# A change to a kernel

A Trainium2 kernel in raw Bass. Each change is traced through the code before it is run; then its result is given, and at the end why.

## The inputs

From the reference program:

~~~python
kernel_name = 'mk_pixart_seq_d2_seqx_r4_7b0447'
~~~

The reference program's inputs, by name, type and shape:

~~~text
x: float32 [8, 112, 256]
ctx_1024: float32 [8, 375, 256]
cond_1024: float32 [8, 256]
L0_xcond_Wq: float32 [256, 256]
L0_xcond_bq: float32 [256]
L0_xcond_Wkv: float32 [256, 512]
L0_xcond_bkv: float32 [512]
L0_xcond_Wp: float32 [256, 256]
L0_xcond_bp: float32 [256]
L0_xcond_Wss_q: float32 [256, 512]
L0_xcond_bss_q: float32 [512]
L0_xcond_Wss_kv: float32 [256, 512]
L0_xcond_bss_kv: float32 [512]
L1_xcond_ada_w: float32 [256, 1536]
L1_xcond_ada_b: float32 [1536]
L1_xcond_qkv_w: float32 [256, 768]
L1_xcond_qkv_b: float32 [768]
L1_xcond_self_o_w: float32 [256, 256]
L1_xcond_self_o_b: float32 [256]
L1_xcond_norm2_g: float32 [256]
L1_xcond_norm2_b: float32 [256]
L1_xcond_q_w: float32 [256, 256]
L1_xcond_q_b: float32 [256]
L1_xcond_kv_w: float32 [256, 512]
L1_xcond_kv_b: float32 [512]
L1_xcond_cross_o_w: float32 [256, 256]
L1_xcond_cross_o_b: float32 [256]
L1_xcond_mlp_w1: float32 [256, 1024]
L1_xcond_mlp_b1: float32 [1024]
L1_xcond_mlp_w2: float32 [1024, 256]
L1_xcond_mlp_b2: float32 [256]
~~~

## The kernel

This version passes the check below. Parts that the changes do not touch are left out, as marked.

~~~python
from contextlib import ExitStack
import numpy as np
import concourse.bass as bass
from concourse import mybir
F32 = mybir.dt.float32
BF16 = mybir.dt.bfloat16
ALU = mybir.AluOpType
ACT = mybir.ActivationFunctionType
AX_X = mybir.AxisListType.X
P = 128
B, T, L, C = 8, 112, 375, 256
H, D = 16, 16
CH = C // P
# ... lines 14 to 16 left out
NT = len(KEYS)
PAIRS = B // 2
SCALE = float(D) ** -0.5
# ... lines 20 to 23 left out
QUAD = 4
DEEP = NTERM * D
AUG = DEEP + 3
MODS = [("q_scale", 1.0), ("q_bias", 0.0), ("kv_scale", 1.0), ("kv_bias", 0.0),
        ("shift_msa", 0.0), ("scale_msa", 1.0), ("shift_mlp", 0.0), ("scale_mlp", 1.0)]
def wait(eng, sem, count):
    if isinstance(count, int) and count <= 0:
        return
    eng.wait_ge(sem, count)
def wait_all(eng, pairs):
# ... lines 34 to 41 stand in the diff
    def take(self, shape, dt=F32):
        words = int(np.prod(shape[1:])) * (2 if dt == BF16 else 4) // 4
        view = self.space[0:shape[0], self.at:self.at + words]
# ... lines 45 to 51 left out
class Semaphores:
    def __init__(self, nc):
        self.nc, self.all = nc, []
# ... lines 55 to 64 left out
def allocate(nc, ctx, dram):
    sh = Shared()
    def sb(name, shape, dt=F32):
        return ctx.enter_context(nc.sbuf_tensor(name, shape, dt))
    sh.dram = dram
    sh.bank = [ctx.enter_context(nc.psum_tensor(f"bank{i}", [P, 512], F32)) for i in range(8)]
    sh.ident = sb("ident", [P, P])
    sh.ident_bf = sb("ident_bf", [P, P], BF16)
    sh.x = sb("x_tokens", [T, B, C])
    sh.ctx = sb("ctx_tokens", [P, B, NT, C])
    sh.ctx_mean = sb("ctx_mean", [P, B, NT])
    sh.ctx_rstd = sb("ctx_rstd", [P, B, NT])
    sh.zero = sb("zero", [P, L])
    sh.silu_t = sb("silu_t", [P, CH, B])
    sh.mod = sb("mod", [P, len(MODS), CH, B])
    gates = [sb(f"gate{g}", [P, B * C]) for g in range(2)]
    sh.gate_space = gates
    sh.gate = [g[0:T, :].rearrange("t (b c) -> t b c", c=C) for g in gates]
    sh.wq0 = sb("wq0", [P, CH, C])
    sh.wkv0 = sb("wkv0", [P, CH, 2 * C])
    sh.wo0 = sb("wo0", [P, CH, C])
    sh.wqkv1 = sb("wqkv1", [P, CH, 3 * C])
    sh.wo1 = sb("wo1", [P, CH, C])
    sh.wq2 = sb("wq2", [P, CH, C])
    sh.wkv2 = sb("wkv2", [P, CH, 2 * C])
    sh.wo2 = sb("wo2", [P, CH, C])
    sh.bcol = sb("bias_columns", [P, 9, CH])
    sh.bhid = sb("bias_hidden", [P, HID // P])
    sh.brow = sb("bias_rows", [P, 7, C])
    sh.q_all = sb("q_stack_all", [AUG, H, WIDE], BF16)
    k_space = sb("k_stack_all", [P, H, WIDE], BF16)
    sh.k_all = k_space[0:AUG]
    mod_w = k_space[:, :, :].rearrange("p h n -> p (h n)").bitcast(F32)
    sh.wss = mod_w[:, 0:CH * 4 * C].rearrange("p (k n) -> p k n", k=CH)
    sh.ctx_t = [mod_w[:, i * CH * L:(i + 1) * CH * L].rearrange("p (c n) -> p c n", c=CH) for i in range(4)]
    at = 4 * CH * L
    sh.w1 = mod_w[:, at:at + CH * HID].rearrange("p (k n) -> p k n", k=CH)
    sh.w2 = mod_w[:, at + CH * HID:at + 2 * CH * HID].rearrange("p (k n) -> p k n", n=C)
    sh.wada = mod_w[:, at:at + CH * 6 * C].rearrange("p (k n) -> p k n", k=CH)
    sh.v_space = sb("v_all", [P, B * H * (D + 1)])
    sh.v_all = sh.v_space[0:T, :].rearrange("t (b h e) -> t b h e", b=B, h=H)
    sh.k_space = sb("k_stack", [P, 2 * H * NT * P // 2])
    stack = Room(sh.k_space)
    sh.k_st = [stack.take([AUG, H, NT * P], BF16) for i in range(2)]
    sh.v_sb = [sb(f"v_tokens{i}", [P, NT, H, D + 1]) for i in range(2)]
# ... lines 110 to 112 left out
def load(nc, sh, ctx, sems, ins):
    def sb(name, shape, dt=F32):
        return ctx.enter_context(nc.sbuf_tensor(name, shape, dt))
    cond, e, den, sig, silu = (sb(n, [B, C]) for n in ("cond", "cond_exp", "cond_den", "cond_sig", "cond_silu"))
    stats = sb("ctx_stats", [P, B, NT, 6])
    mv = sb("ctx_mv", [P, B, NT, 2])
    veps = sb("ctx_veps", [P, B, NT])
    half = sb("ctx_half", [P, B, NT])
    bmod = sb("bmod0", [P, 4, CH])
    cond_in, ctx_zero, zeroed, ident_set, half_set = (
        sems.new(n) for n in ("cond_in", "ctx_zero", "zeroed", "ident_set", "half_set"))
    exp_done, silu_step, silu_ready, silu_t_psum, silu_t_ready, mod_psum = (
        sems.new(n) for n in ("exp_done", "silu_step", "silu_ready", "silu_t_psum", "silu_t_ready", "mod_psum"))
    stats_done, aggr_done, veps_done = (sems.new(n) for n in ("stats_done", "aggr_done", "veps_done"))
    sh.mod_in = sems.new("mod_in")
    sh.x_in = sems.new("x_in")
    sh.wq_in = sems.new("wq_in")
    sh.ctx_in = sems.new("ctx_in")
    sh.w_in = sems.new("w_in")
    sh.late_in = sems.new("late_in")
    sh.mod_done = sems.new("mod_done")
    sh.ctx_stats_done = sems.new("ctx_stats_done")
    sh.consts_done = sems.new("consts_done")
# ... lines 136 to 176 left out
    def gpsimd_late(pool):
        for s in range(2):
            pool.memset(sh.v_sb[s][:, :, :, D:D + 1], 1.0).then_inc(sh.consts_done, 1)
        pool.memset(sh.zero[:, :], 0.0).then_inc(sh.consts_done, 1)
        pool.memset(sh.q_all[:, :, B * T:], 0.0).then_inc(sh.consts_done, 1)
        pool.wait_ge(half_set, 1)
        pool.wait_ge(veps_done, 1)
        pool.tensor_tensor(sh.ctx_rstd[:, :, :], veps[:, :, :], half[:, :, :], ALU.pow).then_inc(sh.ctx_stats_done, 1)
# ... lines 185 to 197 left out
    def vector_mod(dve):
        dve.wait_ge(mod_psum, 1)
        mp = sh.bank[7][:, 0:4 * CH * B].rearrange("p (m k b) -> p m k b", k=CH, b=B)
        for m in range(4):
            for k in range(CH):
                dve.tensor_scalar(sh.mod[:, m, k, :], mp[:, m, k, :], bmod[:, m, k:k + 1], MODS[m][1], ALU.add, ALU.add).then_inc(sh.mod_done, 1)
    def vector_late(dve):
        dve.memset(sh.bank[4][:, :], 0.0).then_inc(sh.consts_done, 1)
        dve.wait_ge(sh.ctx_in, 16 * NT)
        for b in range(B):
            for t in range(NT):
                dve.bn_stats(stats[:, b, t, :], sh.ctx[:, b, t, :]).then_inc(stats_done, 1)
        dve.wait_ge(stats_done, B * NT)
        for b in range(B):
            for t in range(NT):
                dve.bn_aggr(mv[:, b, t, :], stats[:, b, t, :]).then_inc(aggr_done, 1)
        dve.wait_ge(aggr_done, B * NT)
        dve.tensor_scalar(veps[:, :, :], mv[:, :, :, 1], 1e-5, None, ALU.add).then_inc(veps_done, 1)
        dve.tensor_copy(sh.ctx_mean[:, :, :], mv[:, :, :, 0]).then_inc(sh.ctx_stats_done, 1)
    def tensor(pe):
        pe.wait_ge(silu_ready, 1)
        pe.wait_ge(ident_set, 2)
        for k in range(CH):
            last = pe.transpose(sh.bank[6][:, k * B:(k + 1) * B], silu[:, k * P:(k + 1) * P], sh.ident[0:B, 0:B])
        last.then_inc(silu_t_psum, 1)
        pe.wait_ge(silu_t_ready, 1)
        pe.wait_ge(sh.mod_in, 16 * 6)
        for m in range(4):
            for k in range(CH):
                o = (m * CH + k) * B
                for kk in range(CH):
# ... lines 229 to 236 stand in the diff
    bmod = sb("bmod1", [P, 4, CH])
    bgate = sb("bgate", [B, 2, C])
    gates = sb("gates", [B, 2, C])
    bias_in, mod_psum, gate_psum, gates_ready, gate_dram = (
        sems.new(n) for n in ("ada_bias_in", "ada_mod_psum", "gate_psum", "gates_ready", "gate_dram"))
    sh.gate_in = sems.new("gate_in")
    sh.mod1_done = sems.new("mod1_done")
# ... lines 244 to 246 left out
    def sync(sp):
# ... lines 248 to 252 left out
        sp.wait_ge(gates_ready, 2)
        sp.dma_start(sh.dram["gate"], gates[:, :, :]).then_inc(gate_dram, 16)
        sp.wait_ge(gate_dram, 16)
        for g in range(2):
            sp.dma_start(sh.gate[g], sh.dram["gate"][:, g, :].partition_broadcast(T)).then_inc(sh.gate_in, 16)
    def vector(dve):
        dve.wait_ge(bias_in, 16 * 6)
        dve.wait_ge(mod_psum, 1)
        mp = sh.bank[6][:, 0:4 * CH * B].rearrange("p (m k b) -> p m k b", k=CH, b=B)
        for m in range(4):
            for k in range(CH):
                dve.tensor_scalar(sh.mod[:, 4 + m, k, :], mp[:, m, k, :], bmod[:, m, k:k + 1], MODS[4 + m][1], ALU.add, ALU.add).then_inc(sh.mod1_done, 1)
        dve.wait_ge(gate_psum, 1)
        for g in range(2):
            dve.tensor_tensor(gates[:, g, :], sh.bank[7][0:B, g * C:(g + 1) * C], bgate[:, g, :], ALU.add).then_inc(gates_ready, 1)
    def tensor(pe):
        for m in range(4):
            for k in range(CH):
                o = (m * CH + k) * B
                for kk in range(CH):
                    last = pe.matmul(sh.bank[6][:, o:o + B], sh.wada[:, kk, part_at[m] + k * P:part_at[m] + (k + 1) * P],
                                     sh.silu_t[:, kk, :], start=kk == 0, stop=kk == CH - 1)
        last.then_inc(mod_psum, 1)
        for g in range(2):
            for kk in range(CH):
# ... lines 278 to 284 stand in the diff
    def sb(n, shape, dt=F32):
        return ctx.enter_context(nc.sbuf_tensor(f"{name}_{n}", shape, dt))
    def sem(n):
        return sems.new(f"{name}_{n}")
    stats, mv = sb("stats", [T, B, 6]), sb("mv", [T, B, 2])
    veps, half, rstd = (sb(n, [T, B]) for n in ("veps", "half", "rstd"))
# ... lines 291 to 293 left out
    xn = place("xn", [T, B, C])
    xt = [place(f"xt{i}", [P, CH, N4]) for i in range(QUADS)]
# ... lines 296 to 301 left out
    half_set, qb_set, stats_done, aggr_done, veps_done, rstd_done, xn_done = (
        sem(n) for n in ("half_set", "qb_set", "stats_done", "aggr_done", "veps_done", "rstd_done", "xn_done"))
    xt_psum, xt_done, proj_psum, v_psum, full_done, v_done, split = (
        sem(n) for n in ("xt_psum", "xt_done", "proj_psum", "v_psum", "full_done", "v_done", "split"))
    written = sem("written")
    stacked = [sem(f"stacked{i}") for i in range(QUADS)]
    all_of = {"q": sh.q_all, "k": sh.k_all}
    banks_of = {"q": sh.bank[2:4], "k": sh.bank[4:6]}
    bias_col = {"q": qb, "k": sh.bcol[:, 3, :]}
    terms = {"q": TERMS_Q, "k": TERMS_K}
    def vector_norm(dve, first=()):
        wait_all(dve, first)
        for b in range(B):
            if b in (0, QUAD) and name == "p0":
                dve.wait_ge(sh.x_in, 32)
            dve.bn_stats(stats[:, b, :], sh.x[:, b, :]).then_inc(stats_done, 1)
        dve.wait_ge(stats_done, B)
        for b in range(B):
            dve.bn_aggr(mv[:, b, :], stats[:, b, :]).then_inc(aggr_done, 1)
        dve.wait_ge(aggr_done, B)
        dve.tensor_scalar(veps[:, :], mv[:, :, 1], eps, None, ALU.add).then_inc(veps_done, 1)
        dve.tensor_scalar(qb[:, :], bq, SCALE, None, ALU.mult).then_inc(qb_set, 1)
        dve.wait_ge(rstd_done, 1)
        for b in range(B):
            dve.tensor_scalar(xn[:, b, :], sh.x[:, b, :], mv[:, b, 0:1], rstd[:, b:b + 1],
                              ALU.subtract, ALU.mult).then_inc(xn_done, 1)
# ... lines 328 to 371 left out
    def tensor(pe):
        for i in range(QUADS):
# ... lines 374 to 382 left out
            for n, k in enumerate(kinds):
                for m in range(CH):
                    wait(pe, full_done, CH * (NK * (i - 1) + n) + m + 1)
                    for c in range(CH):
                        last = pe.matmul(banks_of[k][m][:, 0:N4], wq[:, c, n * C + m * P:n * C + (m + 1) * P], xt[i][:, c, :],
                                         start=c == 0, stop=c == CH - 1)
                    last.then_inc(proj_psum, 1)
            if qkv:
                if i == 0:
                    wait_all(pe, v_first)
                for j in range(0, QUAD, 2):
                    wait(pe, v_done, 2 * (i - 1) + j // 2 + 1)
                    for jj in (j, j + 1):
                        for c in range(CH):
                            last = pe.matmul(sh.bank[6 + j // 2][0:T, (jj - j) * C:(jj - j + 1) * C], xt[i][:, c, jj * T:(jj + 1) * T],
                                             wq[:, c, 2 * C:3 * C], start=c == 0, stop=c == CH - 1)
                    last.then_inc(v_psum, 1)
    def sync(sp):
        for i in range(QUADS):
            for n, k in enumerate(kinds):
# ... lines 403 to 406 left out
                sp.wait_ge(written, 16 * (at + 1))
                if k == "k" and i == 0:
                    wait_all(sp, k_first)
# ... lines 410 to 416 stand in the diff
def attend(nc, sh, ctx, sems, name, cross, ln, wkv, bk, bv_row, wo, bo_row, gate, stacks, first):
    keys = KEYS if cross else [T]
    nt = len(keys)
# ... lines 420 to 429 left out
    def sb(n, shape, dt=F32):
        return ctx.enter_context(nc.sbuf_tensor(f"{name}_{n}", shape, dt))
    def sem(n):
        return sems.new(f"{name}_{n}")
    score, score_t, pv, cx, ta, tb = [sh.bank[0], sh.bank[1]], [sh.bank[2], sh.bank[3]], sh.bank[4], sh.bank[5], sh.bank[6], sh.bank[7]
# ... lines 435 to 445 left out
        xn = sb("xn", [P, NT, C])
        ct, kf, kr = sh.ctx_t[0:2], sh.ctx_t[2], sh.ctx_t[3]
        kp = sb("kp", [P, 3, CH, L], BF16)
    xn_done, fill_psum, fill_read, split = (sem(n) for n in ("xn_done", "fill_psum", "fill_read", "split"))
    k_written = [sem(f"k_written{c}") for c in range(CH)]
    stacked = [[sem(f"stacked{s}{c}") for c in range(CH)] for s in range(2)]
# ... lines 452 to 454 left out
    nparts_set, pad_set = sem("nparts_set"), sem("pad_set")
    nm_in = [sem(f"nm_in{s}") for s in range(2)]
    st_psum, exp_done, pv_psum, pv_read = (sem(n) for n in ("st_psum", "exp_done", "pv_psum", "pv_read"))
    tail1, rden_done, on_done, tail2, ot_done, tail3, fin, base_done, bog_done, gated_done = (
        sem(n) for n in ("tail1", "rden_done", "on_done", "tail2", "ot_done", "tail3", "fin", "base_done", "bog_done", "gated_done"))
# ... lines 460 to 473 left out
    def pe_fill(pe, slot, k, par):
        n = fill_no(slot, k)
        wait(pe, fill_read, n)
        c_t = ct[par] if k < 4 else ct[1 - par]
        if k < 2:
            if k == 0:
                wait(pe, xn_done, NT * (slot + 3))
            for t, rows in enumerate(keys):
                ins_ = pe.transpose(cx[:, t * P:t * P + rows], xn[0:rows, t, k * P:(k + 1) * P], sh.ident[0:rows, 0:rows])
        elif k < 4:
            m = k - 2
            for c in range(CH):
                ins_ = pe.matmul(cx[:, 0:L], wkv[:, c, m * P:(m + 1) * P], c_t[:, c, :], start=c == 0, stop=c == CH - 1)
        else:
            for t in ((0, 1) if k == 4 else (2,)):
                rows = keys[t]
                for c in range(CH):
                    ins_ = pe.matmul(cx[0:rows, (t % 2) * C:(t % 2 + 1) * C], c_t[:, c, t * P:t * P + rows], wkv[:, c, C:2 * C],
                                     start=c == 0, stop=c == CH - 1)
        ins_.then_inc(fill_psum, 1)
# ... lines 494 to 500 stand in the diff
                pe.wait_ge(stacked[par][1], cnt * 16 * NTERM)
            wait(pe, max_done, NS * b + i - 1)
            for h in range(i * HS, (i + 1) * HS):
                o = (h - i * HS) * T
                w = L if cross else T
                keys_h = sh.k_st[par][0:DEEP, h, 0:w] if cross else sh.k_all[0:DEEP, h, bass.ds(b * T, T)]
                ins_ = pe.matmul(score[i % 2][:, o:o + w], sh.q_all[0:DEEP, h, bass.ds(b * T, P)], keys_h, start=True, stop=True)
            ins_.then_inc(s_psum, 1)
    def pe_max_t(pe, b):
        pe.wait_ge(nm_step, 4 * b + 4)
        wait(pe, ot_done, b - 1)
        pe.transpose(tb[:, CH * T:CH * T + T // 2].bitcast(BF16), nparts[:, :, :].rearrange("t a h -> t (a h)"),
                     sh.ident_bf[0:T, 0:T]).then_inc(nm_psum, 1)
    def pe_scores_t(pe, b, par, u, cnt):
# ... lines 515 to 517 left out
        wait(pe, exp_done, NU * b + u - 1)
        for j in range(GH):
            h = g * GH + j
            keys_h = sh.k_st[par][0:AUG, h, t * P:(t + 1) * P] if cross else sh.k_all[0:AUG, h, bass.ds(b * T, P)]
            ins_ = pe.matmul(score_t[u % 2][:, j * T:(j + 1) * T], keys_h, sh.q_all[0:AUG, h, bass.ds(b * T, T)],
                             start=True, stop=True)
        ins_.then_inc(st_psum, 1)
    def pe_values(pe, b, slot, par, u, cnt):
        g, t = u // nt, u % nt
        if u == 0:
            wait(pe, pv_read, b)
            if cross:
                wait(pe, fill_read, fill_no(slot - 1, 5) + 1)
# ... lines 531 to 534 left out
        for j in range(GH):
            h = g * GH + j
            ins_ = pe.matmul(pv[32 * j:32 * j + D + 1, g * T:(g + 1) * T], sh.v_sb[par][0:rows, t, h, :],
                             prob[u % 2][0:rows, j * T:(j + 1) * T], start=t == 0, stop=t == nt - 1)
        ins_.then_inc(pv_psum, 1)
# ... lines 540 to 546 stand in the diff
        elif step == 1:
            pe.wait_ge(on_done, b + 1)
            pe.wait_ge(nm_done, B if last else b + 2)
            for c in range(CH):
                ins_ = pe.transpose(tb[:, c * T:(c + 1) * T], on[:, c * P:(c + 1) * P], sh.ident[0:T, 0:T])
            ins_.then_inc(tail2, 1)
        else:
            pe.wait_ge(ot_done, b + 1)
            for c in range(CH):
                ins_ = pe.matmul(ta[0:T, 0:C], ot[:, c, :], wo[:, c, :], start=c == 0, stop=c == CH - 1)
            ins_.then_inc(tail3, 1)
    def pe_slot(pe, b, par, cnt, has_e, has_s, has_tail, tail_last=False):
        for u in range(NU + 1):
            if has_e and u < NU:
                pe_scores_t(pe, b, par, u, cnt[0])
            if has_tail and u in TAIL_AT:
# ... lines 563 to 565 left out
            if has_s:
                pe_scores(pe, b + 1, 1 - par, S_AT[u], S_AT[u + 1], cnt[1])
            if has_e and u > 0:
# ... lines 569 to 574 stand in the diff
                rows = keys[u % nt]
                act.wait_ge(st_psum, NU * b + u + 1)
                wait(act, pv_psum, NU * b + u - 1)
# ... lines 578 to 584 stand in the diff
                act.wait_ge(fill_psum, fill_no(b, k) + 1)
                if k < 2:
                    if ln:
                        act.activation(ct[par][:, k, :], cx[:, 0:L], ACT.Identity, bias=sh.mod[:, 3, k, bass.ds(b + 2, 1)],
                                       scale=sh.mod[:, 2, k, bass.ds(b + 2, 1)]).then_inc(fill_read, 1)
                    else:
                        act.activation(ct[par][:, k, :], cx[:, 0:L], ACT.Copy).then_inc(fill_read, 1)
                else:
                    m = k - 2
                    wait(act, split, 8 * (b + 1) + 4 * m + 4)
                    act.activation(kf[:, m, :], cx[:, 0:L], ACT.Identity, bias=bk[:, m:m + 1]).then_inc(fill_read, 1)
        if has_e:
            act.wait_ge(pv_psum, NU * b + NU)
            wait(act, tail1, b)
            act.activation(pv_sb[:, :], pv[:, 0:NG * T], ACT.Copy).then_inc(pv_read, 1)
    def dve_norm_context(dve, b):
        wait(dve, fill_psum, fill_no(b - 3, 1) + 1) if not (isinstance(b, int) and b == 0) else None
        for t in range(NT):
            x_in = sh.ctx[:, bass.ds(b, 1), t, :]
            if ln:
                dve.tensor_scalar(xn[:, t, :], x_in, sh.ctx_mean[:, bass.ds(b, 1), t], sh.ctx_rstd[:, bass.ds(b, 1), t],
                                  ALU.subtract, ALU.mult).then_inc(xn_done, 1)
            else:
                dve.tensor_copy(xn[:, t, :], x_in).then_inc(xn_done, 1)
    def dve_slot(dve, b, par, has_e, has_s, has_tail, norm_next):
        for u in range(NU + 1):
            if has_tail and TAIL_AT.get(u) == 0:
                dve.wait_ge(tail1, b)
# ... lines 613 to 619 stand in the diff
                xb = sh.x[:, bass.ds(b - 1, 1), :].rearrange("t o c -> t (o c)")
                dve.wait_ge(tail3, b)
                dve.wait_ge(base_done, b)
                if gate is None:
                    dve.tensor_tensor(xb, ta[0:T, 0:C], xb, ALU.add).then_inc(fin, 1)
                else:
                    dve.tensor_tensor(gated[:, :], ta[0:T, 0:C], sh.gate[gate][:, bass.ds(b - 1, 1), :].rearrange("t o c -> t (o c)"),
                                      ALU.mult).then_inc(gated_done, 1)
                    dve.wait_ge(gated_done, b)
                    dve.tensor_tensor(xb, gated[:, :], xb, ALU.add).then_inc(fin, 1)
            if u in FILL_AT and FILL_AT[u] >= 4 and has_fill(b, FILL_AT[u]):
                k = FILL_AT[u]
                dve.wait_ge(fill_psum, fill_no(b, k) + 1)
                wait(dve, pv_psum, NU * b)
                for t in ((0, 1) if k == 4 else (2,)):
                    rows = keys[t]
                    ins_ = dve.tensor_tensor(sh.v_sb[1 - par][0:rows, t, :, 0:D],
                                             cx[0:rows, (t % 2) * C:(t % 2 + 1) * C].rearrange("p (h d) -> p h d", d=D),
                                             sh.brow[0:rows, bv_row, :].rearrange("p (h d) -> p h d", d=D), ALU.add)
                ins_.then_inc(fill_read, 1)
# ... lines 640 to 732 left out
    def vector(dve):
        wait_all(dve, first["vector"])
        dve.memset(nparts[:, 3:, :], 0.0).then_inc(nparts_set, 1)
        if cross:
            for s in range(2):
                dve.memset(sh.k_st[s][:, :, L:], 0.0).then_inc(pad_set, 1)
            dve.wait_ge(pad_set, 2)
# ... lines 740 to 745 left out
    def gpsimd(pool):
        wait_all(pool, first["gpsimd"])
        pipeline(pool, lambda b, par, cnt: pool_slot(pool, b, within(b, 0)))
# ... lines 749 to 755 stand in the diff
    with ExitStack() as ctx:
        semaphores = ctx.enter_context(Semaphores(nc))
        def sb(n, shape, dt=F32):
            return ctx.enter_context(nc.sbuf_tensor(f"mlp_{n}", shape, dt))
        def sem(n):
            return semaphores.new(f"mlp_{n}")
        w1, w2 = sh.w1, sh.w2
        stats, mv, veps, half, rstd, pause = sb("stats", [T, 2, 6]), sb("mv", [T, 2, 2]), sb("veps", [T, 2]), sb("half", [T, 2]), sb("rstd", [T, 2]), sb("pause", [T, 1])
        xn = sb("xn", [T, 2, C])
# ... lines 765 to 775 stand in the diff
                with sp.Fori(0, PAIRS) as p:
                    sp.wait_ge(y_step, 3 * p + 3)
                    sp.dma_start(out[bass.ds(2 * p, 2)].rearrange("j n c -> n j c"), yo[:, :, :]).then_inc(stored, 16)
                sp.wait_ge(stored, 16 * PAIRS)
            @block.gpsimd
            def _(pool):
                pool.memset(half[:, :], -0.5).then_inc(half_set, 1)
                pool.wait_ge(half_set, 1)
                with pool.Fori(0, PAIRS) as p:
                    pool.wait_ge(veps_done, p + 1)
# ... lines 786 to 853 stand in the diff
    with ExitStack() as ctx:
        sems = ctx.enter_context(Semaphores(nc))
        ld = load(nc, sh, ctx, sems, ins)
        NM = 4 * CH
        pj = project(nc, sh, ctx, sems, "p0", 1e-5, modulation(sh, 0), modulation(sh, 1), sh.wq0, sh.bcol[:, 0, :], False,
                     {"xn": Room(sh.v_space), "xt": Room(sh.gate_space[0]), "full": Room(sh.gate_space[1]), "rest": Room(sh.gate_space[1][:, 1024:])},
# ... lines 860 to 869 stand in the diff
            ld.sync(sp)
            pj.sync(sp)
            at.sync(sp)
            sp.wait_ge(sh.late_in, 16 * 6)
        @block.gpsimd
# ... lines 875 to 881 stand in the diff
            ld.scalar(act)
            pj.scalar(act)
            at.scalar(act)
# ... lines 885 to 894 stand in the diff
            ld.tensor(pe)
            pj.tensor(pe)
            at.tensor(pe)
def self_attention(nc, sh, ins):
    with ExitStack() as ctx:
        sems = ctx.enter_context(Semaphores(nc))
        md = modulate_second(nc, sh, ctx, sems, ins)
# ... lines 902 to 913 stand in the diff
            md.sync(sp)
            pj.sync(sp)
            at.sync(sp)
# ... lines 917 to 923 stand in the diff
            pool.memset(sh.k_all[96:AUG, :, :], 1.0).then_inc(sh.pad_set, 1)
            pool.wait_ge(sh.pad_set, 3)
            at.gpsimd(pool)
        @block.scalar
        def _(act):
            pj.scalar(act)
# ... lines 930 to 936 stand in the diff
        @block.tensor
        def _(pe):
            md.tensor(pe)
            pj.tensor(pe)
            pe.wait_ge(sh.pad_set, 3)
            at.tensor(pe)
def cross_attention(nc, sh, ins):
    with ExitStack() as ctx:
        sems = ctx.enter_context(Semaphores(nc))
        mlp_in = sems.new("mlp_in")
# ... lines 947 to 953 stand in the diff
            sp.dma_start(sh.w1, ins["L1_xcond_mlp_w1"].rearrange("(k p) n -> p k n", p=P)).then_inc(mlp_in, 16)
            sp.dma_start(sh.w2, ins["L1_xcond_mlp_w2"].rearrange("(k p) n -> p k n", p=P)).then_inc(mlp_in, 16)
            pj.sync(sp)
# ... lines 957 to 959 left out
        def _(pool):
            pj.gpsimd(pool)
            at.gpsimd(pool)
        @block.scalar
        def _(act):
            pj.scalar(act)
# ... lines 966 to 972 stand in the diff
        def _(pe):
            pj.tensor(pe)
            at.tensor(pe)
def build(nc, ins, out):
    dram = {
        "gate": nc.dram_tensor("gate_rows", (B, 2, C), F32, kind="Internal").ap(),
        "q_parts": nc.dram_tensor("q_parts", (B // QUAD, 3, CH, P, QUAD * T), BF16, kind="Internal").ap(),
        "k_parts": nc.dram_tensor("k_parts", (B // QUAD, 3, CH, P, QUAD * T), BF16, kind="Internal").ap(),
        "ctx_k": nc.dram_tensor("ctx_k_parts", (2, 3, CH, P, L), BF16, kind="Internal").ap(),
        "nmax": nc.dram_tensor("nmax_parts", (2, 3 * H, T), BF16, kind="Internal").ap(),
    }
    with ExitStack() as ctx:
        sh = allocate(nc, ctx, dram)
# ... lines 986 to 990 left out
def kernel(**inputs):
# ... lines 992 to 997 left out
    for name, value in inputs.items():
        a = _np.ascontiguousarray(value)
        arrays[f"in_{name}_dram"] = a
        ins[name] = nc.dram_tensor(f"in_{name}_dram", a.shape, _mybir.dt.from_np(a.dtype), kind="ExternalInput").ap()
# ... lines 1002 to 1005 left out
~~~

## The check

Each version is built for the chip and then run in the instruction-level simulator with its race detector on. The run must end, and the outputs must be finite and agree with the reference within bounds. A version can fail by a data race, a semaphore race, a deadlock, NaN or inf, wrong values, a read of memory that it has not written, or a refusal by the build. The simulator fills memory that was never written with NaN and refuses most reads of bytes that still belong to an earlier tile. The race detector takes semaphore waits and drains, with what follows from them, as order. Queue order serves between TensorE's matmuls and transposes, except in the row-tile case below; on another engine it does not order a compute instruction's write after an earlier compute instruction's read, whatever the distance. It also counts as data races, when nothing orders them, two engines on one PSUM bank and 32-partition quadrant, reads included; two matmuls from different row tiles of one tiling mode into one bank and quadrant; and two Pool instructions in which different Q7 cores both read or both write the same 16 partitions, the cores being counted from each operand's start partition. A wait on an engine's compute instruction covers its earlier compute instructions. Most reads of SBUF or PSUM bytes last written under another tensor's name are refused, padding included.

## Change 1, to the kernel above

~~~diff
--- before.py
+++ after.py
@@ -34,8 +34,9 @@
     for sem, count in pairs:
         eng.wait_ge(sem, count)
 class Parts:
-    def __init__(self, **named):
-        self.__dict__.update(named)
+    def __init__(self, tensor, vector, scalar, gpsimd, sync, **more):
+        self.tensor, self.vector, self.scalar, self.gpsimd, self.sync = tensor, vector, scalar, gpsimd, sync
+        self.more = more
 class Room:
     def __init__(self, space):
         self.space, self.at = space, 0
@@ -229,8 +230,7 @@
                     last = pe.matmul(sh.bank[7][:, o:o + B], sh.wss[:, kk, m * C + k * P:m * C + (k + 1) * P],
                                      sh.silu_t[:, kk, :], start=kk == 0, stop=kk == CH - 1)
         last.then_inc(mod_psum, 1)
-    return Parts(sync=sync, gpsimd=gpsimd, gpsimd_late=gpsimd_late, scalar=scalar, vector=vector,
-                 vector_mod=vector_mod, vector_late=vector_late, tensor=tensor)
+    return Parts(tensor, vector, scalar, gpsimd, sync, gpsimd_late=gpsimd_late, vector_mod=vector_mod, vector_late=vector_late)
 def modulate_second(nc, sh, ctx, sems, ins):
     def sb(name, shape, dt=F32):
         return ctx.enter_context(nc.sbuf_tensor(name, shape, dt))
@@ -278,7 +278,7 @@
                 last = pe.matmul(sh.bank[7][0:B, g * C:(g + 1) * C], sh.silu_t[:, kk, :],
                                  sh.wada[:, kk, gate_at[g]:gate_at[g] + C], start=kk == 0, stop=kk == CH - 1)
         last.then_inc(gate_psum, 1)
-    return Parts(sync=sync, vector=vector, tensor=tensor, gate_psum=gate_psum, gates_ready=gates_ready)
+    return Parts(tensor, vector, None, None, sync, gate_psum=gate_psum, gates_ready=gates_ready)
 def project(nc, sh, ctx, sems, name, eps, scale_of, bias_of, wq, bq, qkv, rooms, tensor_first=(), scalar_first=(), k_first=(), v_first=()):
     N4 = QUAD * T
     QUADS = B // QUAD
@@ -410,7 +410,7 @@
                 for s, w in enumerate(terms[k]):
                     sp.dma_start(all_of[k][s * D:(s + 1) * D, :, i * N4:(i + 1) * N4],
                                  d[i, w].rearrange("c (h d) n -> d (c h) n", d=D)).then_inc(stacked[i], 16)
-    return Parts(vector_norm=vector_norm, vector=vector, gpsimd=gpsimd, scalar=scalar, tensor=tensor, sync=sync,
+    return Parts(tensor, vector, scalar, gpsimd, sync, vector_norm=vector_norm,
                  stacked=stacked, stacked_count=16 * NTERM * NK,
                  banks_read=[(full_done, CH * NK * QUADS)] + ([(v_done, 2 * QUADS)] if qkv else []),
                  x_read=[(xn_done, B)])
@@ -494,7 +494,7 @@
     def pe_scores(pe, b, par, lo, hi, cnt):
         for i in range(lo, hi):
             if i == 0 and isinstance(b, int) and b < 2:
-                pe.wait_ge(stacks.stacked[b], stacks.stacked_count)
+                pe.wait_ge(stacks.more["stacked"][b], stacks.more["stacked_count"])
             if cross and i == 0:
                 pe.wait_ge(stacked[par][0], cnt * 16 * NTERM)
             if cross and i * HS == HC:
@@ -540,7 +540,6 @@
     def pe_tail(pe, b, step, last):
         if step == 0:
             pe.wait_ge(pv_read, b + 1)
-            wait(pe, fin, b)
             for g in range(NG):
                 ins_ = pe.transpose(ta[0:T, g * P:(g + 1) * P], pv_sb[:, g * T:(g + 1) * T], sh.ident[:, :])
             ins_.then_inc(tail1, 1)
@@ -569,6 +568,8 @@
                 pe_values(pe, b, b, par, u - 1, cnt[0])
         if has_s:
             pe_max_t(pe, b + 1)
+        if has_tail:
+            pe.wait_ge(fin, b)
     def act_slot(act, b, par, has_e, has_tail):
         for u in range(NU + 1):
             if has_e and u < NU:
@@ -578,7 +579,6 @@
                 act.activation(prob[u % 2][0:rows, :], score_t[u % 2][0:rows, 0:GH * T], ACT.Exp).then_inc(exp_done, 1)
             if has_tail and TAIL_AT.get(u) == 1:
                 act.wait_ge(tail2, b)
-                wait(act, tail3, b - 1)
                 act.activation(ot[:, :, :], tb[:, 0:CH * T].rearrange("p (c n) -> p c n", c=CH), ACT.Copy).then_inc(ot_done, 1)
             if u in FILL_AT and FILL_AT[u] < 4 and has_fill(b, FILL_AT[u]):
                 k = FILL_AT[u]
@@ -613,7 +613,6 @@
                 tp = ta[0:T, :].rearrange("t (h e) -> t h e", e=32)
                 dve.reciprocal(rden[:, :], tp[:, :, D]).then_inc(rden_done, 1)
                 dve.wait_ge(rden_done, b)
-                wait(dve, tail2, b - 1)
                 dve.tensor_tensor(on[:, :].rearrange("t (h d) -> t h d", d=D), tp[:, :, 0:D],
                                   rden[:, :].rearrange("t (h o) -> t h o", o=1).broadcast_to([T, H, D]), ALU.mult).then_inc(on_done, 1)
             if has_tail and TAIL_AT.get(u) == 2:
@@ -749,7 +748,7 @@
     def sync(sp):
         wait_all(sp, first["sync"])
         pipeline(sp, lambda b, par, cnt: sp_slot(sp, b, par, within(b, 1), within(b, 2)))
-    return Parts(tensor=tensor, scalar=scalar, vector=vector, gpsimd=gpsimd, sync=sync)
+    return Parts(tensor, vector, scalar, gpsimd, sync)
 def phase_mlp(nc, sh, ins, out):
     N2 = 2 * T
     NH = HID // P
@@ -765,11 +764,66 @@
         xt = sb("xt", [P, CH, N2])
         hid = sb("hid", [P, NH, N2])
         y, yg, yo = sb("y", [T, 2, C]), sb("yg", [T, 2, C]), sb("yo", [T, 2, C])
-        w_in, half_set, stats_done, aggr_done, veps_done, rstd_done, xn_done = (
-            sem(n) for n in ("w_in", "half_set", "stats_done", "aggr_done", "veps_done", "rstd_done", "xn_done"))
+        half_set, stats_done, aggr_done, veps_done, rstd_done, xn_done = (
+            sem(n) for n in ("half_set", "stats_done", "aggr_done", "veps_done", "rstd_done", "xn_done"))
         xt_psum, xt_done, h_psum, hid_done, y_psum, y_step, stored = (
             sem(n) for n in ("xt_psum", "xt_done", "h_psum", "hid_done", "y_psum", "y_step", "stored"))
-        y_bank = sh.bank[7]
+        xt_bank, y_bank = sh.bank[0], sh.bank[7]
+        def norm(dve, p):
+            for j in range(2):
+                dve.bn_stats(stats[:, j, :], sh.x[:, bass.ds(2 * p + j, 1), :]).then_inc(stats_done, 1)
+            dve.wait_ge(stats_done, 2 * p + 2)
+            dve.memset(pause[:, :], 0.0)
+            for j in range(2):
+                dve.bn_aggr(mv[:, j, :], stats[:, j, :]).then_inc(aggr_done, 1)
+            dve.wait_ge(aggr_done, 2 * p + 2)
+            dve.tensor_scalar(veps[:, :], mv[:, :, 1], 1e-6, None, ALU.add).then_inc(veps_done, 1)
+            dve.wait_ge(rstd_done, p + 1)
+            wait(dve, xt_psum, p)
+            for j in range(2):
+                dve.tensor_scalar(xn[:, j, :], sh.x[:, bass.ds(2 * p + j, 1), :], mv[:, j, 0:1], rstd[:, j:j + 1],
+                                  ALU.subtract, ALU.mult).then_inc(xn_done, 1)
+        def modulate(dve, p):
+            dve.wait_ge(xt_psum, p + 1)
+            for c in range(CH):
+                for j in range(2):
+                    o = (c * 2 + j) * T
+                    dve.tensor_scalar(xt[:, c, j * T:(j + 1) * T], xt_bank[:, o:o + T], sh.mod[:, 7, c, bass.ds(2 * p + j, 1)],
+                                      sh.mod[:, 6, c, bass.ds(2 * p + j, 1)], ALU.mult, ALU.add).then_inc(xt_done, 1)
+        def finish(dve, p):
+            dve.wait_ge(y_psum, p + 1)
+            dve.tensor_tensor(y[:, :, :], y_bank[0:T, :].rearrange("t (j c) -> t j c", j=2),
+                              sh.brow[0:T, 6:7, :].broadcast_to([T, 2, C]), ALU.add).then_inc(y_step, 1)
+            dve.wait_ge(y_step, 3 * p + 1)
+            dve.tensor_tensor(yg[:, :, :], y[:, :, :], sh.gate[1][:, bass.ds(2 * p, 2), :], ALU.mult).then_inc(y_step, 1)
+            dve.wait_ge(y_step, 3 * p + 2)
+            wait(dve, stored, 16 * p)
+            dve.tensor_tensor(yo[:, :, :], yg[:, :, :], sh.x[:, bass.ds(2 * p, 2), :], ALU.add).then_inc(y_step, 1)
+        def transposes(pe, p):
+            pe.wait_ge(xn_done, 2 * p + 2)
+            wait(pe, xt_done, 4 * p)
+            for c in range(CH):
+                for j in range(2):
+                    o = (c * 2 + j) * T
+                    last = pe.transpose(xt_bank[:, o:o + T], xn[:, j, c * P:(c + 1) * P], sh.ident[0:T, 0:T])
+            last.then_inc(xt_psum, 1)
+        def first_matmuls(pe, p):
+            pe.wait_ge(xt_done, 4 * p + 4)
+            for m in range(NH):
+                wait(pe, hid_done, NH * p + m - 3)
+                for c in range(CH):
+                    last = pe.matmul(sh.bank[1 + m % 4][:, 0:N2], w1[:, c, m * P:(m + 1) * P], xt[:, c, :],
+                                     start=c == 0, stop=c == CH - 1)
+                last.then_inc(h_psum, 1)
+        def second_matmuls(pe, p):
+            wait(pe, y_step, 3 * p - 2)
+            for j in range(2):
+                for m in range(NH):
+                    if j == 0:
+                        pe.wait_ge(hid_done, NH * p + m + 1)
+                    last = pe.matmul(y_bank[0:T, j * C:(j + 1) * C], hid[:, m, j * T:(j + 1) * T], w2[:, m, :],
+                                     start=m == 0, stop=m == NH - 1)
+            last.then_inc(y_psum, 1)
         with nc.Block() as block:
             @block.sync
             def _(sp):
@@ -786,68 +840,40 @@
                     pool.tensor_tensor(rstd[:, :], veps[:, :], half[:, :], ALU.pow).then_inc(rstd_done, 1)
             @block.vector
             def _(dve):
-                with dve.Fori(0, PAIRS) as p:
-                    for j in range(2):
-                        dve.bn_stats(stats[:, j, :], sh.x[:, bass.ds(2 * p + j, 1), :]).then_inc(stats_done, 1)
-                    dve.wait_ge(stats_done, 2 * p + 2)
-                    dve.memset(pause[:, :], 0.0)
-                    for j in range(2):
-                        dve.bn_aggr(mv[:, j, :], stats[:, j, :]).then_inc(aggr_done, 1)
-                    dve.wait_ge(aggr_done, 2 * p + 2)
-                    dve.tensor_scalar(veps[:, :], mv[:, :, 1], 1e-6, None, ALU.add).then_inc(veps_done, 1)
-                    dve.wait_ge(rstd_done, p + 1)
-                    dve.wait_ge(xt_psum, p + 0)
-                    for j in range(2):
-                        dve.tensor_scalar(xn[:, j, :], sh.x[:, bass.ds(2 * p + j, 1), :], mv[:, j, 0:1], rstd[:, j:j + 1],
-                                          ALU.subtract, ALU.mult).then_inc(xn_done, 1)
-                    dve.wait_ge(y_psum, p + 1)
-                    dve.tensor_tensor(y[:, :, :], y_bank[0:T, :].rearrange("t (j c) -> t j c", j=2),
-                                      sh.brow[0:T, 6:7, :].broadcast_to([T, 2, C]), ALU.add).then_inc(y_step, 1)
-                    dve.wait_ge(y_step, 3 * p + 1)
-                    dve.tensor_tensor(yg[:, :, :], y[:, :, :], sh.gate[1][:, bass.ds(2 * p, 2), :], ALU.mult).then_inc(y_step, 1)
-                    dve.wait_ge(y_step, 3 * p + 2)
-                    dve.wait_ge(stored, 16 * p)
-                    dve.tensor_tensor(yo[:, :, :], yg[:, :, :], sh.x[:, bass.ds(2 * p, 2), :], ALU.add).then_inc(y_step, 1)
+                norm(dve, 0)
+                modulate(dve, 0)
+                norm(dve, 1)
+                modulate(dve, 1)
+                finish(dve, 0)
+                with dve.Fori(1, PAIRS - 1) as p:
+                    norm(dve, p + 1)
+                    modulate(dve, p + 1)
+                    finish(dve, p)
+                finish(dve, PAIRS - 1)
             @block.scalar
             def _(act):
-                with act.Fori(0, PAIRS) as p:
-                    act.wait_ge(xt_psum, p + 1)
-                    for c in range(CH):
-                        for j in range(2):
-                            o = (c * 2 + j) * T
-                            act.activation(xt[:, c, j * T:(j + 1) * T], sh.bank[0][:, o:o + T], ACT.Identity,
-                                           bias=sh.mod[:, 6, c, bass.ds(2 * p + j, 1)],
-                                           scale=sh.mod[:, 7, c, bass.ds(2 * p + j, 1)]).then_inc(xt_done, 1)
+                def hidden(p):
                     for m in range(NH):
                         act.wait_ge(h_psum, NH * p + m + 1)
                         if m == 0:
-                            act.wait_ge(y_psum, p + 0)
+                            wait(act, y_psum, p)
                         act.activation(hid[:, m, :], sh.bank[1 + m % 4][:, 0:N2], ACT.Gelu_apprx_tanh,
                                        bias=sh.bhid[:, m:m + 1]).then_inc(hid_done, 1)
+                hidden(0)
+                with act.Fori(1, PAIRS) as p:
+                    hidden(p)
             @block.tensor
             def _(pe):
-                with pe.Fori(0, PAIRS) as p:
-                    pe.wait_ge(xn_done, 2 * p + 2)
-                    for c in range(CH):
-                        for j in range(2):
-                            o = (c * 2 + j) * T
-                            ins_ = pe.transpose(sh.bank[0][:, o:o + T], xn[:, j, c * P:(c + 1) * P], sh.ident[0:T, 0:T])
-                    ins_.then_inc(xt_psum, 1)
-                    pe.wait_ge(xt_done, 4 * p + 4)
-                    for m in range(NH):
-                        if m >= 4:
-                            pe.wait_ge(hid_done, NH * p + m - 3)
-                        for c in range(CH):
-                            ins_ = pe.matmul(sh.bank[1 + m % 4][:, 0:N2], w1[:, c, m * P:(m + 1) * P], xt[:, c, :],
-                                             start=c == 0, stop=c == CH - 1)
-                        ins_.then_inc(h_psum, 1)
-                    pe.wait_ge(hid_done, NH * p + NH)
-                    pe.wait_ge(y_step, 3 * p)
-                    for j in range(2):
-                        for m in range(NH):
-                            ins_ = pe.matmul(y_bank[0:T, j * C:(j + 1) * C], hid[:, m, j * T:(j + 1) * T], w2[:, m, :],
-                                             start=m == 0, stop=m == NH - 1)
-                    ins_.then_inc(y_psum, 1)
+                transposes(pe, 0)
+                first_matmuls(pe, 0)
+                transposes(pe, 1)
+                second_matmuls(pe, 0)
+                with pe.Fori(1, PAIRS - 1) as p:
+                    first_matmuls(pe, p)
+                    transposes(pe, p + 1)
+                    second_matmuls(pe, p)
+                first_matmuls(pe, PAIRS - 1)
+                second_matmuls(pe, PAIRS - 1)
 def modulation(sh, m):
     return lambda c, b: sh.mod[:, m, c, b:b + 1]
 def first_layer(nc, sh, ins):
@@ -860,10 +886,10 @@
                      tensor_first=[(sh.wq_in, 16 * 10)], scalar_first=[(sh.mod_done, NM)])
         w_all = 16 * 9
         at = attend(nc, sh, ctx, sems, "a0", True, True, sh.wkv0, sh.bcol[:, 1, :], 0, sh.wo0, 1, None, pj, {
-            "tensor": pj.banks_read + [(sh.mod_done, NM), (sh.w_in, w_all), (sh.consts_done, 5)],
+            "tensor": pj.more["banks_read"] + [(sh.mod_done, NM), (sh.w_in, w_all), (sh.consts_done, 5)],
             "scalar": [(sh.consts_done, 5)],
             "vector": [(sh.ctx_stats_done, 2), (sh.w_in, w_all)], "sync": [],
-            "gpsimd": pj.x_read + [(sh.w_in, w_all), (sh.consts_done, 5)]})
+            "gpsimd": pj.more["x_read"] + [(sh.w_in, w_all), (sh.consts_done, 5)]})
         block = ctx.enter_context(nc.Block())
         @block.sync
         def _(sp):
@@ -875,7 +901,7 @@
         def _(pool):
             ld.gpsimd(pool)
             pj.gpsimd(pool)
-            ld.gpsimd_late(pool)
+            ld.more["gpsimd_late"](pool)
             at.gpsimd(pool)
         @block.scalar
         def _(act):
@@ -885,10 +911,10 @@
         @block.vector
         def _(dve):
             ld.vector(dve)
-            pj.vector_norm(dve, [(sh.wq_in, 16 * 10)])
-            ld.vector_mod(dve)
+            pj.more["vector_norm"](dve, [(sh.wq_in, 16 * 10)])
+            ld.more["vector_mod"](dve)
             pj.vector(dve)
-            ld.vector_late(dve)
+            ld.more["vector_late"](dve)
             at.vector(dve)
         @block.tensor
         def _(pe):
@@ -902,12 +928,12 @@
         stack = Room(sh.k_space)
         pj = project(nc, sh, ctx, sems, "p1", 1e-6, modulation(sh, 5), modulation(sh, 4), sh.wqkv1, sh.bcol[:, 2, :], True,
                      {n: stack for n in ("full", "rest", "part")},
-                     scalar_first=[(sh.mod1_done, 4 * CH)], k_first=[(md.gate_psum, 1)],
-                     v_first=[(sh.mod1_done, 4 * CH), (md.gates_ready, 2)])
+                     scalar_first=[(sh.mod1_done, 4 * CH)], k_first=[(md.more["gate_psum"], 1)],
+                     v_first=[(sh.mod1_done, 4 * CH), (md.more["gates_ready"], 2)])
         sh.pad_set = sems.new("pad_set")
         at = attend(nc, sh, ctx, sems, "a1", False, False, None, None, 2, sh.wo1, 3, 0, pj, {
-            "tensor": pj.banks_read, "scalar": [], "vector": [], "gpsimd": pj.x_read + [(sh.gate_in, 32)],
-            "sync": pj.banks_read + [(sh.pad_set, 3)]})
+            "tensor": pj.more["banks_read"], "scalar": [], "vector": [], "gpsimd": pj.more["x_read"] + [(sh.gate_in, 32)],
+            "sync": pj.more["banks_read"] + [(sh.pad_set, 3)]})
         block = ctx.enter_context(nc.Block())
         @block.sync
         def _(sp):
@@ -917,7 +943,7 @@
         @block.gpsimd
         def _(pool):
             pj.gpsimd(pool)
-            pool.wait_ge(md.gate_psum, 1)
+            pool.wait_ge(md.more["gate_psum"], 1)
             pool.memset(sh.k_all[:, :, B * T:], 0.0).then_inc(sh.pad_set, 1)
             pool.memset(sh.v_all[:, :, :, D:D + 1], 1.0).then_inc(sh.pad_set, 1)
             pool.wait_ge(sh.pad_set, 2)
@@ -930,7 +956,7 @@
             at.scalar(act)
         @block.vector
         def _(dve):
-            pj.vector_norm(dve)
+            pj.more["vector_norm"](dve)
             md.vector(dve)
             pj.vector(dve)
             at.vector(dve)
@@ -947,7 +973,7 @@
         pj = project(nc, sh, ctx, sems, "p2", 1e-6, lambda c, b: sh.bcol[:, 4, c:c + 1], lambda c, b: sh.bcol[:, 5, c:c + 1],
                      sh.wq2, sh.bcol[:, 6, :], False, {"xn": Room(sh.v_space), "xt": Room(sh.gate_space[0])})
         at = attend(nc, sh, ctx, sems, "a2", True, False, sh.wkv2, sh.bcol[:, 7, :], 4, sh.wo2, 5, None, pj, {
-            "tensor": pj.banks_read, "scalar": [], "vector": [], "gpsimd": pj.x_read, "sync": []})
+            "tensor": pj.more["banks_read"], "scalar": [], "vector": [], "gpsimd": pj.more["x_read"], "sync": []})
         block = ctx.enter_context(nc.Block())
         @block.sync
         def _(sp):
@@ -966,7 +992,7 @@
             at.scalar(act)
         @block.vector
         def _(dve):
-            pj.vector_norm(dve)
+            pj.more["vector_norm"](dve)
             pj.vector(dve)
             at.vector(dve)
         @block.tensor
~~~

### Trace

1. Hunks in order.
 - `Parts` takes five named engine functions, and the rest go into `more`.
 - The returns of `load`, `modulate_second` and `project` follow, and `pe_scores` reads `stacks.more["stacked"]`.
 - `pe_tail` loses `wait(pe, fin, b)`; `pe_slot` gains `pe.wait_ge(fin, b)` at its end.
 - `act_slot` loses `wait(act, tail3, b - 1)` before `ot`; `dve_slot` loses `wait(dve, tail2, b - 1)` before `on`.
 - `attend` returns by position.
 - `phase_mlp` drops the unused `w_in`, moves the modulation into `xt` from ScalarE to VectorE, and skews the loops by one pair. It touches bank 0, banks 1-4, bank 7, `xn`, `xt`, `hid`, `mv`, `veps`, `rstd`, `y`, `yg`, `yo`.
 - The callers use `.more[...]`.

2. `Parts`. Is any name left unresolved? `load` passes `tensor, vector, scalar, gpsimd, sync`; the callers already used `ld.gpsimd`, `ld.scalar` and `ld.vector`. `md` gets None for scalar and gpsimd, and the printed blocks call only `md.sync`, `md.vector`, `md.tensor`. `vector_norm`, `vector_mod`, `vector_late`, `gpsimd_late`, `banks_read`, `x_read`, `gate_psum`, `gates_ready` all go through `more`, with matching keys. The order `tensor, vector, scalar, gpsimd, sync` is the same at each return. No printed use is left behind.

3. Tail, bank 6 (`ta`). Slot b handles the tail of item b-1: VectorE waits `tail1, b` and ends with `fin` reaching b. Old: step 0 for item b-1 waited `fin >= b-1`. New: slot b-1 ends with `fin >= b-1`, before any instruction of slot b. Slot 1 has no earlier tail and ends at `fin >= 1`; slot 2's transposes into `ta` then follow the read for item 0. The last tail slot waits 8, and VectorE adds 8 in all. The cover of `ta` is at least as early as before.

4. `ot` without `tail3`. Could ScalarE overwrite `ot` while item b-2's matmuls read it? ScalarE waits `tail2 >= b`. That increment is issued in slot b, after TensorE passed `fin >= b-1`. VectorE's `fin` number b-1 comes after `dve.wait_ge(tail3, b)` taken in slot b-1, so `tail3 >= b-1`. The chain tail3, fin, tail2 orders the read before the write. For b=2: tail3=1, fin=1, tail2=2.

5. `on` without `tail2`. VectorE waits `tail1, b` first. Item b-1's `tail1` transposes come after TensorE's `fin >= b-1`, hence after item b-2's `tail3`, whose matmuls follow its `tail2` transposes. The Trainium skill's PSUM page says matmuls start and complete in program order, so the reads of `on` are finished. Ordered.

6. Can the new wait deadlock? For `fin` number b, VectorE needs `tail3, b`, which TensorE issues inside slot b, and `base_done, b` from GpSimd. The fills and scores VectorE consumes in slot b are also issued by TensorE before the end of that slot. `pe_max_t(pe, b + 1)` already makes TensorE wait at that point for VectorE's `nm_step` count of 4(b+1)+4. GpSimd's slot body is left out; no printed line makes `base_done` depend on TensorE's slot b+1.

7. MLP, TensorE order: T(0), F(0), T(1), S(0); for p=1,2: F(p), T(p+1), S(p); F(3), S(3). VectorE: N(0), M(0), N(1), M(1), finish(0); for p=1,2: N(p+1), M(p+1), finish(p); finish(3). Each item 0 to 3 occurs once.

8. `xt` has one buffer. Does M(1) overwrite it while F(0) reads it? M(1) waits `xt_psum, 2`; T(1) is queued after F(0), and matmuls complete in order. The same holds for M(2) after F(1) and M(3) after F(2).

9. Bank 0. T(p) has `wait(pe, xt_done, 4 * p)`: 4 before T(1), 8 before T(2), 12 before T(3). Each M adds 4, so all VectorE reads have ended. Columns reach 3*112+112=448, within 512.

10. `xn`, `mv`, `veps`, `rstd`, `stats`. N(1) writes `xn` after `xt_psum >= 1`. `mv` is rewritten in N(1) after M(0) waited `xt_psum, 1`, which follows `xn_done` 2, so both the xn reads and the earlier veps read have finished. `stats` is reused after `aggr_done, 2`. `veps` is rewritten after `rstd_done, 1`. GpSimd rewrites `rstd` after `veps_done, 2`, which covers VectorE's earlier reads of it. The loop trips repeat this one higher, through N(3).

11. Banks 1-4. `wait(pe, hid_done, NH * p + m - 3)`: p=0, m=4 waits 1, the read of m=0 in that bank. For p=1, m=0 the wait is NH-3, the read of m=NH-4. That is the same bank if NH is a multiple of 4; HID's line is left out. The old wait for all of NH before S(p) is gone. In its place S(p) waits `NH * p + m + 1` for each m in j=0; j=1 follows with all of them.

12. `hid` overwritten by hidden(p): at m=0 ScalarE has `wait(act, y_psum, p)`, so S(p-1) is done. S(0) precedes F(1) on TensorE, so no cycle forms.

13. Bank 7. S(p) waits `y_step, 3p-2`: 1, 4, 7 for p=1, 2, 3. These are the first adds of finish(0), (1), (2), the only readers of the bank. The two column groups j=0 and j=1 run one after the other, so the second start flag clears nothing still open.

14. `y`, `yg`, `yo`. finish(1) writes `y` after finish(0) waited `y_step, 2`, past the yg read. It writes `yg` after `y_step, 4`, which includes yo's increment 3. `yo` waits `stored, 16p`; only p stores can be issued by then.

15. Liveness. M(1) needs T(1), after F(0), which needs M(0) and hidden(0); hidden(0) skips its y wait. S(1) needs finish(0), issued after M(1). F(1) needs `xt_done` 8 from M(1). F(3) needs 16 from M(3), ahead of finish(2). finish(3) needs S(3), which needs `y_step` 7. No cycle.

16. Operands and arithmetic. `tensor_scalar` reads bank 0 as its single PSUM tensor, with two fp32 [P,1] scalars from `sh.mod`: `mult` by row 7, then `add` row 6. That equals the old scale and bias, with legal types and memories. The dynamic pointer scalar form already occurs in `dve_norm_context`.

17. Weighing. No fault was found. The riskiest access is M(p+1) writing the only `xt`, closed by `dve.wait_ge(xt_psum, p + 1)` behind in-order F(p). Next comes the dropped tail wait on `fin`, closed by `pe.wait_ge(fin, b)`. What remains is unseen code around the new end-of-slot wait. The version is expected to pass.

Verdict before the run: it passes the check (chance of passing: 89 in 100).

### Result

The version passed the check.

## Why change 1 passed

A near version failed with a data race:

~~~text
PsumBankConflict: PSUM bank conflict (core 0): PE WRITE(bank6) and the earlier DVE READ(bank6) both use PSUM bank 6, partitions 0-31, and nothing orders them: the earlier instruction is DVE instruction #340 and engine PE is only synchronized with DVE instructions through #339.
Prior Instruction I-1727 : DVE TensorTensor wait:S[a0_base_done]>=7 out=[dt.float32@x_tokens_set+1536:[[2048, 112], [1, 256]]] in=[dt.float32@bank6_set:[[512, 112], [1, 256]], dt.float32@x_tokens_set+1536:[[2048, 112], [1, 256]]] op=AluOpType.add  update:S[a0_fin]++1
[cut]
~~~

From that version to this one (the hunks that bear on the fault; 2 others are left out):

~~~diff
--- before.py
+++ after.py
@@ -569,4 +569,6 @@
         if has_s:
             pe_max_t(pe, b + 1)
+        if has_tail:
+            pe.wait_ge(fin, b)
     def act_slot(act, b, par, has_e, has_tail):
         for u in range(NU + 1):
~~~

The riskiest place is bank 6, `ta`. The change deletes `wait(pe, fin, b)` from step 0 of `pe_tail`, and with it the direct order between VectorE's last read of `ta` for one item and TensorE's transposes into `ta` for the next. The line that restores it is `pe.wait_ge(fin, b)` at the end of `pe_slot` under `if has_tail`: slot b ends only when `fin` has reached b, so the next slot's transposes follow that read.

The near version lacks that line. Its message names a PE write of bank 6 against the earlier VectorE instruction I-1727, an add that reads `bank6_set` and `x_tokens_set` and increments `a0_fin`. In the code that is `dve.tensor_tensor(xb, ta[0:T, 0:C], xb, ALU.add).then_inc(fin, 1)`, the `gate is None` branch. TensorE was synchronised with VectorE only through instruction #339, one short of it. The exact PE instruction is cut; likely it is a step 0 transpose.

The deciding rule, two engines on one PSUM bank and quadrant needing an order, stands in the message and on the PSUM skill page, which reports an error and wrong data on the chip. Two further hunks between the versions are not printed, but the message names bank 6 and the `a0_fin` semaphore, so the wait is what matters.

The trace in hindsight. The forecast was right. Step 3 decided it: the tail wait moved to the slot's end and still precedes every later write of `ta`. Steps 4 and 5 rest the dropped `tail3` and `tail2` waits on the same `fin` chain, but the remaining waits on `tail2` and `tail1` cover them already, since a wait on an engine's compute instruction covers its earlier compute instructions; the new line carries the removed `fin` wait. Step 6 rested partly on the left-out GpSimd slot body behind `base_done`; the pass settles that the end-of-slot wait does not deadlock. Step 11 depended on NH being a multiple of 4, with HID's line left out; the pass is consistent with it.

To carry over. When a change moves a wait that guards a reused PSUM bank, check that the new place still precedes the next write of that bank, and that other waits removed with it follow from the waits that remain.
